# Router logits computed expert-major in one PSUM bank half, copied to SBUF and turned back by transposes, with the top-2 chain moved later on VectorE

A Trainium2 kernel in raw Bass, reviewed for correctness before it was run.

## The reference

~~~python
import numpy as np
import jax
import jax.numpy as jnp
def _softmax(x, axis=-1):
    return jax.nn.softmax(x, axis=axis)
def _gelu(x):
    return jax.nn.gelu(x, approximate=True)
def _silu(x):
    return jax.nn.silu(x)
def _sigmoid(x):
    return jax.nn.sigmoid(x)
def _layernorm(x, axis=-1, eps=1e-05):
    m = jnp.mean(x, axis=axis, keepdims=True)
    v = jnp.var(x, axis=axis, keepdims=True)
    return (x - m) / jnp.sqrt(v + eps)
def _scatter_add(tgt, idx, src, axis=0):
    return tgt.at[idx].add(src)
def _segment_sum(src, seg, n):
    return jax.ops.segment_sum(src, seg, n)
kernel_name = 'mk_xattn_ffn_d1_seqx_r4_22b2cf'
def setup_inputs(seed: int=0):
    np.random.seed(seed)
    _w = jnp.asarray
    def _rec_inputs():
        import jax
        import jax.numpy as jnp
        _rk = jax.random.key(seed)
        x = 7.22e-05 + 1 * jax.random.normal(jax.random.fold_in(_rk, 1), (16, 256, 256), jnp.float32)
        _lenS = 256 - jax.random.randint(jax.random.fold_in(_rk, 7), (16,), 0, max(1, 256 // 4) + 1, jnp.int32)
        _lenS2 = 120 - jax.random.randint(jax.random.fold_in(_rk, 8), (16,), 0, max(1, 120 // 4) + 1, jnp.int32)
        _ctx_1024P = jax.random.normal(jax.random.fold_in(_rk, 11), (16, 16, 256), jnp.float32)
        _ctx_1024c = jax.random.dirichlet(jax.random.fold_in(_rk, 511), 0.3 * jnp.ones((16,), jnp.float32), (16, 120))
        _ctx_1024t = jnp.einsum('bsk,bkd->bsd', _ctx_1024c, _ctx_1024P)
        _ctx_1024t = _ctx_1024t * jax.lax.rsqrt(jnp.mean(jnp.square(_ctx_1024t)) + 1e-12) * 0.953939
        ctx_1024 = 4.13588e-05 + 0.999923 * (_ctx_1024t + 0.3 * jax.random.normal(jax.random.fold_in(_rk, 611), (16, 120, 256), jnp.float32))
        return (x, ctx_1024)
    x, ctx_1024 = _rec_inputs()
    def _L0_xattn_setup():
        import jax, jax.numpy as jnp
        import numpy as np
        import math
        B, SQ, SK, D = (4, 512, 512, 256)
        key = jax.random.key(seed)
        ks = jax.random.split(key, 9)
        s = 1.0 / math.sqrt(D)
        return {'q': jax.random.normal(ks[0], (B, SQ, D), jnp.float32), 'k': jax.random.normal(ks[1], (B, SK, D), jnp.float32), 'v': jax.random.normal(ks[2], (B, SK, D), jnp.float32), 'Wq': jax.random.normal(ks[3], (D, D), jnp.float32) * s, 'bq': jax.random.normal(ks[4], (D,), jnp.float32) * s, 'Wk': jax.random.normal(ks[5], (D, D), jnp.float32) * s, 'bk': jax.random.normal(ks[6], (D,), jnp.float32) * s, 'Wv': jax.random.normal(ks[7], (D, D), jnp.float32) * s, 'bv': jax.random.normal(ks[8], (D,), jnp.float32) * s}
    _L0_xattn_all = _L0_xattn_setup()
    _L0_xattn_in = {k: v for k, v in _L0_xattn_all.items() if k in ('Wq', 'bq', 'Wk', 'bk', 'Wv', 'bv')}
    del _L0_xattn_all
    def _L0_ffn_setup():
        import jax, jax.numpy as jnp
        import numpy as np
        E = 8
        TOP_K = 2
        H = 256
        F = 1024
        LN_EPS = 1e-12
        key = jax.random.key(seed)
        ks = jax.random.split(key, 9)
        s = lambda k, shape, scale: jax.random.normal(k, shape, dtype=jnp.float32) * scale
        return {'hidden_states': s(ks[0], (4, 512, H), 1.0), 'Wr': s(ks[1], (E, H), 0.02), 'br': jnp.zeros((E,), jnp.float32), 'W1': s(ks[2], (E, F, H), 0.02), 'b1': jnp.zeros((E, F), jnp.float32), 'W2': s(ks[3], (E, H, F), 0.02), 'b2': jnp.zeros((E, H), jnp.float32), 'ln_w': jnp.ones((H,), jnp.float32), 'ln_b': jnp.zeros((H,), jnp.float32)}
    _L0_ffn_all = _L0_ffn_setup()
    _L0_ffn_in = {k: v for k, v in _L0_ffn_all.items() if k in ('Wr', 'br', 'W1', 'b1', 'W2', 'b2', 'ln_w', 'ln_b')}
    del _L0_ffn_all
    return {'x': x, 'ctx_1024': ctx_1024, 'L0_xattn_Wq': _L0_xattn_in['Wq'], 'L0_xattn_bq': _L0_xattn_in['bq'], 'L0_xattn_Wk': _L0_xattn_in['Wk'], 'L0_xattn_bk': _L0_xattn_in['bk'], 'L0_xattn_Wv': _L0_xattn_in['Wv'], 'L0_xattn_bv': _L0_xattn_in['bv'], 'L0_ffn_Wr': _L0_ffn_in['Wr'], 'L0_ffn_br': _L0_ffn_in['br'], 'L0_ffn_W1': _L0_ffn_in['W1'], 'L0_ffn_b1': _L0_ffn_in['b1'], 'L0_ffn_W2': _L0_ffn_in['W2'], 'L0_ffn_b2': _L0_ffn_in['b2'], 'L0_ffn_ln_w': _L0_ffn_in['ln_w'], 'L0_ffn_ln_b': _L0_ffn_in['ln_b']}
def reference(x, ctx_1024, L0_xattn_Wq, L0_xattn_bq, L0_xattn_Wk, L0_xattn_bk, L0_xattn_Wv, L0_xattn_bv, L0_ffn_Wr, L0_ffn_br, L0_ffn_W1, L0_ffn_b1, L0_ffn_W2, L0_ffn_b2, L0_ffn_ln_w, L0_ffn_ln_b):
    import jax
    import jax.numpy as jnp
    def _L0_xattn_ref(q, k, v, Wq, bq, Wk, bk, Wv, bv):
        import jax, jax.numpy as jnp
        import numpy as np
        import math
        B, SQ, SK, D = (4, 512, 512, 256)
        qp = jnp.einsum('bsd,ed->bse', q, Wq) + bq
        kp = jnp.einsum('bsd,ed->bse', k, Wk) + bk
        vp = jnp.einsum('bsd,ed->bse', v, Wv) + bv
        scale = 1.0 / jnp.sqrt(jnp.asarray(kp.shape[-1], qp.dtype))
        scores = jnp.einsum('bqd,bkd->bqk', qp, kp) * scale
        attn = jax.nn.softmax(scores, axis=-1)
        return jnp.einsum('bqk,bkd->bqd', attn, vp)
    def _L0_ffn_ref(hidden_states, Wr, br, W1, b1, W2, b2, ln_w, ln_b):
        import jax, jax.numpy as jnp
        import numpy as np
        E = 8
        TOP_K = 2
        H = 256
        F = 1024
        LN_EPS = 1e-12
        bsz, seqlen, h = hidden_states.shape
        x = hidden_states.reshape(-1, h)
        logits = x @ Wr.T + br
        topk_vals, topk_idx = jax.lax.top_k(logits, TOP_K)
        topk_w = jax.nn.softmax(topk_vals, axis=-1)
        out = jnp.zeros_like(x)
        for e in range(E):
            cw = jnp.sum(topk_w * (topk_idx == e), axis=-1)
            y = jax.nn.gelu(x @ W1[e].T + b1[e], approximate=False) @ W2[e].T + b2[e]
            out = out + cw[:, None] * y
        z = out + x
        mu = jnp.mean(z, axis=-1, keepdims=True)
        var = jnp.mean(jnp.square(z - mu), axis=-1, keepdims=True)
        z = (z - mu) * jax.lax.rsqrt(var + LN_EPS) * ln_w + ln_b
        return z.reshape(bsz, seqlen, h)
    x = x + _L0_xattn_ref(_layernorm(x, axis=-1), ctx_1024, ctx_1024, L0_xattn_Wq, L0_xattn_bq, L0_xattn_Wk, L0_xattn_bk, L0_xattn_Wv, L0_xattn_bv)
    x = x + _L0_ffn_ref(_layernorm(x, axis=-1), L0_ffn_Wr, L0_ffn_br, L0_ffn_W1, L0_ffn_b1, L0_ffn_W2, L0_ffn_b2, L0_ffn_ln_w, L0_ffn_ln_b)
    return x
_drawn_inputs = setup_inputs
def setup_inputs(seed=0):
    import zlib
    import numpy as np
    out = dict(_drawn_inputs(seed))
    spreads = {'L0_ffn_br': (0.0, 0.1),
     'L0_ffn_b1': (0.0, 0.676),
     'L0_ffn_b2': (0.0, 0.1),
     'L0_ffn_ln_w': (1.0, 0.2),
     'L0_ffn_ln_b': (0.0, 0.1)}
    factors = {'L0_xattn_bq': 4.64, 'L0_xattn_bk': 8.0}
    for name, (base, spread) in spreads.items():
        noise = np.random.default_rng([zlib.crc32(name.encode()), seed]).standard_normal(out[name].shape)
        drawn = base * np.exp(spread * noise) if base else spread * noise
        out[name] = jnp.asarray(drawn.astype(out[name].dtype))
    for name, factor in factors.items():
        out[name] = (out[name] * factor).astype(out[name].dtype)
    return out
~~~

## The kernel before

This version passed the check below.

Parts that the change does not touch are left out, as marked.

~~~python
from contextlib import ExitStack
import concourse.bass as bass
from concourse import mybir
F32 = mybir.dt.float32
F16 = mybir.dt.float16
BF16 = mybir.dt.bfloat16
I32 = mybir.dt.int32
U32 = mybir.dt.uint32
ALU = mybir.AluOpType
ACT = mybir.ActivationFunctionType
AX = mybir.AxisListType
P = 128
EPS_LN = 1e-5
EPS_FFN = 1e-12
W_SCALE = 64.0
def at_least(eng, sem, n):
    if not (isinstance(n, int) and n <= 0):
        eng.wait_ge(sem, n)
def alone(eng, sem, n, tally):
    if not (isinstance(n, int) and n <= 0):
        eng.wait_ge(sem, n)
        eng.sem_inc(tally, 1)
def build(nc, x, ctx_in, Wq, bq, Wk, bk, Wv, bv, Wr, br, W1, b1, W2, b2, ln_w, ln_b, out):
    NB, SQ, D = x.shape
    SK = ctx_in.shape[1]
    E, FF, _ = W1.shape
    KD = D // P
    KF = FF // P
    TJ = SQ // P
    NT = NB * TJ
    TOK = NB * SQ
    TOPK = 2
    TB = 2
    BT = TB * P
    FULL = TOPK * TOK // BT
    SHORT = E - 1
    BLOCKS = FULL + SHORT
    PER_EXPERT = TOK // P
    FIRST = 4
    PAIR_OF = E * PER_EXPERT // TB
    FAR = 1 << 20
    NOWHERE = 99
    OPEN = (E - 1) * (BT - 1) + SHORT * P
    ON_TIME = 8
    ON_TIME_AT = 11
    HANDED = 5
    UNITS = E * PER_EXPERT + E * TB
    SCALE = float(D) ** -0.5
    assert KD == 2 and TJ == 2 and NB == 2 * E and FULL % 4 == 0 and SHORT % 2 == 1 and SK <= P
    SEATS = E * PER_EXPERT
    tokens_dram = nc.dram_tensor("tokens_dram", (TOK, D + E), F32).ap()
    sums_dram = nc.dram_tensor("sums_dram", (TOK + UNITS * P, D), F32).ap()
# ... lines 53 to 59 left out
    with ExitStack() as stack:
        def sb(name, shape, dt=F32):
            return stack.enter_context(nc.sbuf_tensor(name, shape, dt))
        def sem(name):
            return stack.enter_context(nc.semaphore(name))
        def sem2(name):
            return [sem(f"{name}{i}") for i in range(2)]
        WE = KF * D
# ... lines 68 to 84 left out
        wvt = sb("wvt", [P, KD, D])
        wrt = sb("wrt", [P, KD, E])
        g_col = sb("g_col", [P, KD])
        key_fold = sb("key_fold", [P, KD])
        bv_bc = sb("bv_bc", [P, D])
        br_bc = sb("br_bc", [P, E])
        b1t = sb("b1t", [P, E * KF])
        stage = [sb(f"stage{i}", [P, KF * D]) for i in range(2)]
        late_lo = w2lo[:, (E - 2) * WE:].bitcast(F32)
        late_hi = w2hi[:, (E - 2) * WE:].bitcast(F32)
        wqkv = late_lo[:, 0:3 * KD * D].rearrange("p (w k d) -> p w k d", w=3, k=KD)
        wr_in = late_hi[0:E, 0:D]
# ... lines 97 to 108 left out
        xn2 = [sb(f"xn2_{i}", [P, TJ, D]) for i in range(2)]
        xnt = sb("xnt", [P, KD, SQ])
        work = sb("work", [P, KD * SQ + 2 * KD * SK + 2 * D + 112 + TJ * SK + TJ * P])
        cut = [0]
        def piece(rows, cols):
            cut[0] += cols
            return work[0:rows, cut[0] - cols:cut[0]]
        xn2t = piece(P, KD * SQ).rearrange("p (k q) -> p k q", k=KD)
        ctxt = piece(P, KD * SK).rearrange("p (k s) -> p k s", k=KD)
        kt = piece(P, KD * SK).rearrange("p (k s) -> p k s", k=KD)
        v_sb = [piece(SK, D) for i in range(2)]
        least = sb("least", [P, TJ])
        probs = piece(P, TJ * SK).rearrange("p (j s) -> p j s", j=TJ)
        psum_p = sb("psum_p", [P, TJ])
        rinv = sb("rinv", [P, TJ])
        pt = piece(SK, TJ * P).rearrange("p (j q) -> p j q", j=TJ)
        lg = sb("lg", [P, TJ, E])
        mx = [sb(f"mx{i}", [P, TJ, E]) for i in range(2)]
        ix = sb("ix", [P, TJ, E], U32)
        oh = [sb(f"oh{i}", [P, TJ, TOPK, E]) for i in range(2)]
        chosen = sb("chosen", [P, TJ, E], BF16)
        slot_e = sb("slot_e", [P, TJ, E])
        prod = sb("prod", [P, TJ, TOPK, E])
        slots = sb("slots", [P, TJ * TOPK], I32)
        seat_row = sb("seat_row", [P, TJ * TOPK], I32)
        seat_unit = sb("seat_unit", [P, TJ * TOPK], I32)
        unfilled = [w2hi[:, e * WE + 1536:(e + 1) * WE] for e in range(3)]
        hot_row = [unfilled[0][:, i * P:(i + 1) * P] for i in range(TJ * TOPK)]
        hot_unit = [unfilled[1 + i // 2][:, (i % 2) * SEATS:(i % 2 + 1) * SEATS] for i in range(TJ * TOPK)]
        seat_token = mt[:, :, :].rearrange("p k d -> p (k d)")[:, 0:UNITS].bitcast(I32)
        seat_target = wvt[:, :, :].rearrange("p k d -> p (k d)")[:, 0:UNITS].bitcast(I32)
        gap = sb("gap", [P, TJ])
        gate2 = sb("gate2", [P, TJ, TOPK])
        gate_sum = sb("gate_sum", [P, TJ])
        gate_oh = sb("gate_oh", [P, TJ, TOPK, E])
        cw = [sb(f"cw{i}", [P, TJ, E]) for i in range(2)]
        list_at = sb("list_at", [P, BLOCKS], F16)
        half_full = sb("half_full", [P, PER_EXPERT // TB])
        pair_key = sb("pair_key", [P, PAIR_OF])
        first_seat = sb("first_seat", [P, P], F16)
        own = sb("own", [P, E])
        pair_start = sb("pair_start", [P, 1])
# ... lines 151 to 177 left out
        hhi = stage[1][:, 0:KF * P].bitcast(F16)
        hlo = stage[1][:, KF * P:2 * KF * P].bitcast(F16)
        z_all = w1hi[:, :].bitcast(F32).rearrange("p (b j d) -> p b j d", b=NB, j=TJ)
        w1lo_f = w1lo[:, :].bitcast(F32)
        PAIRS = (NB - ON_TIME) // 2
        PT = 2 * TJ
        st3 = w1lo_f[:, 0:PAIRS * PT * 6].rearrange("p (q t s) -> p q t s", q=PAIRS, t=PT)
        mv3 = w1lo_f[:, 512:512 + PAIRS * PT * 2].rearrange("p (q t s) -> p q t s", q=PAIRS, t=PT)
        nmu3, ve3, scale3, shift3 = (w1lo_f[:, 640 + 64 * i:640 + 64 * i + PAIRS * PT].rearrange("p (q t) -> p q t", q=PAIRS)
                                     for i in range(4))
        bank = [stack.enter_context(nc.psum_tensor(f"bank{i}", [P, 512], F32)) for i in range(8)]
        b_x = bank[0][:, :].rearrange("p (k q) -> p k q", k=KD)
        b_ctxt = bank[1][:, 0:KD * SK].rearrange("p (k s) -> p k s", k=KD)
        b_kt = bank[1][:, 256:256 + KD * SK].rearrange("p (k s) -> p k s", k=KD)
        b_v = bank[2][0:SK, 0:D]
        b_s = bank[3][:, 0:TJ * SK].rearrange("p (j s) -> p j s", j=TJ)
        b_pt = bank[3][0:SK, 256:512].rearrange("p (j q) -> p j q", j=TJ)
        b_o = bank[4][:, :].rearrange("p (j d) -> p j d", j=TJ)
        b_lg = bank[1][:, 512 - TJ * E:].rearrange("p (j e) -> p j e", j=TJ)
        b_w = [bank[5][:, :], bank[6][:, :]]
        b_seats = bank[7][:, 0:SEATS]
        b_rank = bank[7][:, SEATS:SEATS + TJ * E].rearrange("p (j e) -> p j e", j=TJ)
        f_h = bank[0:4]
        f_x = bank[4][:, :].rearrange("p (k q) -> p k q", k=KD)
        t_keys = bank[0][:, 0:PAIR_OF]
        t_marks = bank[1][:, 0:4]
        t_list = bank[2][0:1, 0:BLOCKS]
        f_y = [bank[5 + t][:, 0:D] for t in range(TB)]
        HB = len(f_h)
        SETTLED = (FIRST + SHORT + 1) // 2
        assert ON_TIME_AT + ON_TIME == BLOCKS // 2
        assert 2 * SQ * (NB - ON_TIME - 2) >= BT + OPEN
        for i in range(ON_TIME):
            assert 2 * SQ * (NB - i - 1) >= BT * (BLOCKS - 2 * (ON_TIME_AT + i) + 1) + OPEN
        def tiles(m, p):
            return 1 if isinstance(m, int) and FIRST <= 2 * m + p < FIRST + SHORT else TB
        def landed(m, p):
            if isinstance(m, int):
                return 16 * sum(tiles(i, p) for i in range(m))
            return 16 * TB * m - 16 * len([j for j in range(FIRST, FIRST + SHORT) if j % 2 == p])
        def quarters(j, q):
            return min(HB, 2 * q + 2) if isinstance(j, int) and j == FIRST + SHORT else q + 1
        consts_pool = sem("consts_pool")
        pool_self = sem("pool_self")
# ... lines 222 to 238 left out
        k_mm = sem("k_mm")
        kt_ready = sem("kt_ready")
        v_mm = sem("v_mm")
        v_ready = sem("v_ready")
        xt_mm = sem("xt_mm")
        xnt_ready = sem("xnt_ready")
        s_mm = sem("s_mm")
        max_ready = sem("max_ready")
        exp_ready = sem("exp_ready")
        pt_mm = sem("pt_mm")
        pt_ready = sem("pt_ready")
        o_mm = sem("o_mm")
        x1_ready = sem("x1_ready")
        x2t_mm = sem("x2t_mm")
        xn2t_ready = sem("xn2t_ready")
        lg_mm = sem("lg_mm")
        chosen_ready = sem("chosen_ready")
        rank_mm = sem("rank_mm")
        rank_kept = sem("rank_kept")
        hot_ready = sem("hot_ready")
        seats_mm = sem("seats_mm")
        seats_ready = sem("seats_ready")
        spare_ready = sem("spare_ready")
        table_ready = sem("table_ready")
        table_mm = sem("table_mm")
        b2_loaded = sem2("b2_loaded")
        early_loaded = sem2("early_loaded")
        early_self = sem("early_self")
        early_stats = sem("early_stats")
        early_norm = sem("early_norm")
        early_rn = sem("early_rn")
        early_zn = sem("early_zn")
        early_zw = sem("early_zw")
        early_done = sem("early_done")
        gated = sem("gated")
        cw_stored = sem2("cw_stored")
        gate_kept = sem("gate_kept")
# ... lines 276 to 307 left out
        norm_self = sem("norm_self")
        tally_dve = sem("tally_dve")
        tally_pool = sem("tally_pool")
        stats_self = sem("stats_self")
# ... lines 312 to 315 left out
        N_SMALL = 6
        PEEL = 8
        GROUPS = 3
        LATE = 4
        SLOTS = (1, 3)
        TOPS = 4
        SLOTTED = 4
# ... lines 323 to 354 left out
        def _(sp):
# ... lines 356 to 371 left out
            def load_late(r):
                sp.wait_ge(w_mm, GROUPS * (NB - 1) if r == 0 else GROUPS * NB + 4 * (r - 1))
                e = slice(4 * (r % 2), 4 * (r % 2) + 4)
                if r < 2:
# ... lines 376 to 389 left out
            sp.dma_start(bv_bc[:, :], bv.partition_broadcast(P)).then_inc(small_loaded, 16)
            sp.dma_start(br_bc[:, :], br.partition_broadcast(P)).then_inc(small_loaded, 16)
            load_rows_in(0, 0)
            load_weights(0, 0)
            load_rows_in(0, 1)
            load_weights(0, 1)
            def store_gates(m, p):
                b = 2 * m + p
                sp.wait_ge(gated, b + 1)
                sp.dma_start(tok_v[:, bass.ds(b, 1), :, D:].rearrange("p a j e -> p (a j) e"), cw[p][:, :, :]).then_inc(cw_stored[p], 16)
            def step(t, u, measure, project, attend, renorm, route, publish, after, keep):
                ahead = measure is not None and not (isinstance(t, int) and t < 2)
                if ahead:
# ... lines 403 to 405 left out
                if route is not None:
                    mr, pr = route
                    r = 2 * mr + pr
                    sp.wait_ge(xn2_ready, r + 1)
                    sp.dma_start(tok_v[:, bass.ds(r, 1), :, 0:D].rearrange("p a j d -> p (a j) d"), xn2[pr][:, :, :]).then_inc(xn2_stored[pr], 16)
                    sp.dma_start(sums_v[:, bass.ds(r, 1), :, :].rearrange("p a j d -> p (a j) d"), xn2[pr][:, :, :]).then_inc(xn2_stored[pr], 16)
                if ahead:
                    load_weights(*measure)
# ... lines 414 to 466 left out
        def _(pool):
# ... lines 468 to 507 left out
            def norm(count, mean, var, nmu, ve, half, scale, shift, eps, ready):
# ... lines 509 to 513 left out
                nc.gpsimd.tensor_tensor(shift, nmu, scale, ALU.mult).then_inc(ready, 1)
            def step(t, u, measure, project, attend, renorm, route, publish, after, keep):
                if measure is not None or renorm is not None:
                    w = slice(0 if measure is not None else 1, 2 if renorm is not None else 1)
# ... lines 518 to 522 left out
                if publish is not None:
                    m, p = publish
                    k = 2 * m + p
                    alone(pool, top_self, TOPS * k + TOPS, tally_pool)
                    nc.gpsimd.tensor_tensor(gap[:, :], mx[p][:, :, 1], mx[p][:, :, 0], ALU.subtract).then_inc(gate_diff, 1)
                    alone(pool, gate_exp, k + 1, tally_pool)
                    nc.gpsimd.tensor_scalar(gate_sum[:, :], gap[:, :], 1.0, None, ALU.add).then_inc(gate_self, 1)
# ... lines 530 to 539 left out
                    at_least(pool, cw_stored[p], 16 * m)
                    nc.gpsimd.tensor_tensor(cw[p][:, :, :], gate_oh[:, :, 0, :], gate_oh[:, :, 1, :], ALU.add).then_inc(gated, 1)
            steps(pool, step, 5)
            pool.wait_ge(o_mm, NB)
# ... lines 544 to 640 left out
        def _(pe):
# ... lines 642 to 654 left out
            for c in range(KD):
                nc.tensor.transpose(bank[4][:, c * E:(c + 1) * E], wr_in[:, c * P:(c + 1) * P], ident[0:E, 0:E])
            nc.tensor.transpose(bank[4][:, 64:64 + E * KF], b1_in, ident[0:E * KF, 0:E * KF]).then_inc(setup_mm, 1)
            pe.wait_ge(bq_spread, 1)
            for c in range(KD):
# ... lines 660 to 671 left out
            def transpose_group(t, project, i):
# ... lines 673 to 675 left out
                if starts:
                    pe.wait_ge(w_loaded[p], 16 * (e + 1) if project is not None else 16 * (E + 4 * (second_w + 1)))
                at_least(pe, wlo_ready, n - 1)
                for q in range(4):
# ... lines 680 to 692 left out
            def step(t, u, measure, project, attend, renorm, route, publish, after, keep):
                if attend is not None:
                    ma, pa = attend
                    a = 2 * ma + pa
                    pe.wait_ge(xnt_ready, a + 1)
                    pe.wait_ge(kt_ready, a + 1)
                    pe.wait_ge(v_ready, a + 1)
                    at_least(pe, pt_ready, a)
# ... lines 701 to 705 left out
                if project is not None:
                    m, p = project
                    b = 2 * m + p
                    pe.wait_ge(ctx_loaded[p], 16 * (m + 1))
                    at_least(pe, kt_ready, b)
                    at_least(pe, top_self, TOPS * (b - 4) + 1 if not isinstance(b, int) or b > 3 else 0)
                    for k in range(KD):
                        ins = nc.tensor.transpose(b_ctxt[:, k, :], ctx_sb[p][0:SK, k * P:(k + 1) * P], ident[0:SK, 0:SK])
                    ins.then_inc(ctxt_mm, 1)
                transpose_group(t, project, 0)
                if route is not None:
                    mr, pr = route
                    r = 2 * mr + pr
                    pe.wait_ge(xn2_ready, r + 1)
                    pe.wait_ge(xnt_ready, min(t - 1, NB) if isinstance(t, int) else t - 1)
                    turned(b_x, xn2[pr], x2t_mm)
                if project is not None:
                    pe.wait_ge(ctxt_ready, b + 1)
# ... lines 724 to 739 left out
                    turned(b_x, xn[p], xt_mm)
                if project is not None:
                    for c in range(KD):
                        for k in range(KD):
                            ins = nc.tensor.matmul(b_kt[:, c, :], mt[:, k, c * P:(c + 1) * P], ctxt[:, k, :],
                                                   start=(k == 0), stop=(k == KD - 1))
                    ins.then_inc(k_mm, 1)
                if attend is not None:
                    pe.wait_ge(exp_ready, a + 1)
                    for j in range(TJ):
                        ins = nc.tensor.transpose(b_pt[:, j, :], probs[:, j, :], ident[:, :])
                    ins.then_inc(pt_mm, 1)
                transpose_group(t, project, 1)
                if route is not None:
                    pe.wait_ge(xn2t_ready, r + 1)
                    at_least(pe, kt_ready, b + 1 if project is not None else NB)
                    for j in range(TJ):
                        for k in range(KD):
                            ins = nc.tensor.matmul(b_lg[:, j, :], xn2t[:, k, j * P:(j + 1) * P], wrt[:, k, :],
                                                   start=(k == 0), stop=(k == KD - 1))
                    ins.then_inc(lg_mm, 1)
                if publish is not None:
                    pe.wait_ge(slot_self, SLOTTED * k2 + 1)
                    nc.tensor.matmul(b_rank[:, 0, :], upto[:, :], chosen[:, 0, :], start=False, stop=True, skip_group_check=True)
                    nc.tensor.matmul(b_rank[:, 0, :], ones_bf[:, :], chosen[:, 1, :], start=False, stop=True, skip_group_check=True)
                    nc.tensor.matmul(b_rank[:, 1, :], upto[:, :], chosen[:, 1, :], start=False, stop=True,
                                     skip_group_check=True).then_inc(rank_kept, 1)
                if attend is not None:
                    pe.wait_ge(pt_ready, a + 1)
                    at_least(pe, x1_ready, a)
                    for j in range(TJ):
                        ins = nc.tensor.matmul(b_o[:, j, :], pt[:, j, :], v_sb[pa], start=True, stop=True)
                    ins.then_inc(o_mm, 1)
                transpose_group(t, project, 2)
                if publish is not None:
                    pe.wait_ge(hot_ready, k2 + 1)
                    for i in range(TJ * TOPK):
                        ins = nc.tensor.matmul(b_seats, hot_row[i], hot_unit[i], start=False, stop=True,
                                               skip_group_check=True)
                    ins.then_inc(seats_mm, 1)
                transpose_group(t, project, 3)
            steps(pe, step, 5)
            late_groups(transpose_group, 0, 1)
            pe.wait_ge(table_ready, 1)
            nc.tensor.matmul(t_marks[:, 0:2], before[:, :], marks, start=True, stop=True)
            nc.tensor.matmul(t_marks[:, 2:4], ones_bf[:, :], marks, start=True, stop=True).then_inc(table_mm, 1)
            pe.wait_ge(table_ready, 2)
            nc.tensor.matmul(t_keys, first_seat[:, :], code_h.rearrange("p (i t) -> p i t", t=TB)[:, :, 0],
                             start=True, stop=True).then_inc(table_mm, 1)
# ... lines 789 to 793 left out
            def turn(m, p):
# ... lines 795 to 797 left out
                for k in range(KD):
                    for t in range(tiles(m, p)):
                        ins = nc.tensor.transpose(f_x[:, k, t * P:(t + 1) * P], xg[p][:, t, k * P:(k + 1) * P], ident[:, :])
                ins.then_inc(xg_mm, 1)
            def weights_at(m, p):
                return pe.value_load(woff[0:1, bass.ds(2 * m + p, 1)], min_val=0, max_val=(E - 1) * WE)
            def up(m, p, at, after, beside=None):
                j = 2 * m + p
# ... lines 806 to 849 left out
            LAST = BLOCKS // 2 - 1
# ... lines 851 to 872 left out
            for t in range(TB):
                for c in range(KF):
                    col = bass.ds(at + c * D, D)
                    h = slice((c * TB + t) * P, (c * TB + t + 1) * P)
                    nc.tensor.matmul(f_y[t], hhi[:, h], w2hi[:, col], start=(c == 0), stop=False)
                    nc.tensor.matmul(f_y[t], hhi[:, h], w2lo[:, col], start=False, stop=False)
                    ins = nc.tensor.matmul(f_y[t], hlo[:, h], w2hi[:, col], start=False, stop=(c == KF - 1))
                ins.then_inc(y_mm, HB // TB)
        @block.scalar
        def _(act):
            act.wait_ge(setup_mm, 2)
            for c in range(KD):
                ins = nc.scalar.copy(wvt[:, c, :], bank[2 + c][:, 0:D])
            ins.then_inc(setup_ev, 1)
            act.wait_ge(setup_mm, 3)
            nc.scalar.copy(wrt[:, :, :], bank[4][:, 0:KD * E].rearrange("p (k e) -> p k e", k=KD))
            nc.scalar.copy(b1t[:, :], bank[4][:, 64:64 + E * KF]).then_inc(setup_ev, 1)
            act.wait_ge(setup_mm, 5)
            nc.scalar.activation(key_fold[:, :], bank[5][:, 0:2], ACT.Copy, scale=-SCALE)
# ... lines 892 to 897 left out
            def high_part(t, project, i):
# ... lines 899 to 901 left out
                act.wait_ge(w_mm, n + 1)
                dst = w2hi if second_w else w1hi
                nc.scalar.activation(dst[:, bass.ds(e * WE + g * 512, 512)], b_w[w], ACT.Copy,
                                     scale=W_SCALE).then_inc(whi_ready, 1)
            def normalised(out, batch, u, which, done):
                for j in range(TJ):
                    ins = nc.scalar.activation(out[:, j, :], x1[:, bass.ds(batch, 1), j, :].rearrange("p a d -> p (a d)"),
                                               ACT.Identity, bias=rn[u][:, which, 1, j:j + 1], scale=rn[u][:, which, 0, j:j + 1])
                ins.then_inc(done, 1)
            def step(t, u, measure, project, attend, renorm, route, publish, after, keep):
                if project is not None:
                    m, p = project
                    b = 2 * m + p
                    act.wait_ge(ctxt_mm, b + 1)
                    nc.scalar.copy(ctxt[:, :, :], b_ctxt).then_inc(ctxt_ready, 1)
                if route is not None:
                    mr, pr = route
                    r = 2 * mr + pr
                    act.wait_ge(x2t_mm, r + 1)
                    at_least(act, lg_mm, r)
                    nc.scalar.copy(xn2t[:, :, :], b_x).then_inc(xn2t_ready, 1)
                if attend is not None:
                    ma, pa = attend
                    a = 2 * ma + pa
                    act.wait_ge(max_ready, a + 1)
                    for j in range(TJ):
                        ins = nc.scalar.activation(probs[:, j, :], b_s[:, j, :], ACT.Exp, bias=least[:, j:j + 1],
                                                   scale=-1.0, accum_out=psum_p[:, j:j + 1])
                    ins.then_inc(exp_ready, 1)
                high_part(t, project, 0)
                if project is not None:
                    act.wait_ge(xt_mm, b + 1)
                    nc.scalar.activation(xnt[:, :, :], b_x, ACT.Identity, bias=ones[:, 0:1]).then_inc(xnt_ready, 1)
                if project is not None:
                    act.wait_ge(k_mm, b + 1)
                    for c in range(KD):
                        ins = nc.scalar.activation(kt[:, c, :], b_kt[:, c, :], ACT.Identity, bias=g_col[:, c:c + 1])
                    ins.then_inc(kt_ready, 1)
                if attend is not None:
                    act.wait_ge(pt_mm, a + 1)
                    nc.scalar.copy(pt[:, :, :], b_pt).then_inc(pt_ready, 1)
                high_part(t, project, 1)
                if measure is not None:
                    mn, pn = measure
                    act.wait_ge(rn_ready, t + 1)
                    at_least(act, xt_mm, t - 1)
                    normalised(xn[pn], 2 * mn + pn, u, 0, xn_ready)
                if publish is not None:
                    act.wait_ge(gate_diff, 2 * publish[0] + publish[1] + 1)
                    nc.scalar.activation(gap[:, :], gap[:, :], ACT.Exp).then_inc(gate_exp, 1)
                high_part(t, project, 2)
                if renorm is not None:
                    ms, ps = renorm
                    n = 2 * ms + ps
                    act.wait_ge(rn_ready, t + 1)
                    at_least(act, x2t_mm, n - 1)
                    at_least(act, xn2_stored[ps], 32 * ms)
# ... lines 959 to 964 left out
            def x_high(m, p):
# ... lines 966 to 968 left out
                bt = tiles(m, p) * P
                nc.scalar.copy(xhi[:, :, 0:bt], f_x[:, :, 0:bt]).then_inc(xhi_ready, 1)
            def gelu(m, p, q):
                j = 2 * m + p
# ... lines 973 to 1029 left out
        def _(dve):
# ... lines 1031 to 1039 left out
            chain(nc.vector.tensor_scalar(bqk[:, 0, :], bqk[:, 0, :], 1.0 / D, None, ALU.mult))
            nc.vector.tensor_copy(bq_rep, bqk[:, 0, :].unsqueeze(2).to_broadcast([P, KD, P])).then_inc(bq_spread, 1)
            def low_part(t, project, i):
                if group_of(t, project, i) is None:
                    return
# ... lines 1045 to 1052 left out
            def step(t, u, measure, project, attend, renorm, route, publish, after, keep):
                m, p = project or (0, 0)
                ma, pa = attend or (0, 0)
                mr, pr = route or (0, 0)
                mk, pk = publish or (0, 0)
                b, a, r, k = 2 * m + p, 2 * ma + pa, 2 * mr + pr, 2 * mk + pk
                if attend is not None:
                    dve.wait_ge(s_mm, a + 1)
                    nc.vector.tensor_reduce(least[:, :], b_s, AX.X, ALU.min).then_inc(max_ready, 1)
                measured = [(w, 2 * z[0] + z[1]) for w, z in enumerate((measure, renorm)) if z is not None]
                if measured:
                    at_least(dve, rn_ready, t - 1)
                    if measure is not None:
                        alone(dve, x_loaded[measure[1]], 16 * (measure[0] + 1), tally_dve)
                    if renorm is not None:
                        alone(dve, x1_ready, t - 2, tally_dve)
                    for w, n in measured:
                        for j in range(TJ):
                            ins = nc.vector.bn_stats(st[u][:, w, j, :], rows_of(n, j))
                    ins.then_inc(stats_self, 1)
                if publish is not None:
                    dve.wait_ge(rank_mm, k + 1)
                    nc.vector.tensor_tensor(slot_e[:, :, :], b_rank, slot0[:, :].unsqueeze(1).to_broadcast([P, TJ, E]), ALU.add).then_inc(slot_self, 1)
                    dve.wait_ge(slot_self, SLOTTED * k + 1)
                    nc.vector.tensor_tensor(prod[:, :, :, :], oh[pk][:, :, :, :],
                                            slot_e[:, :, :].unsqueeze(2).to_broadcast([P, TJ, TOPK, E]), ALU.mult).then_inc(slot_self, 1)
                if measured:
                    alone(dve, stats_self, t + 1, tally_dve)
                    for w, n in measured:
                        for j in range(TJ):
                            ins = nc.vector.bn_aggr(mv[u][:, w, j, :], st[u][:, w, j, :])
                    ins.then_inc(stats_ready, 1)
                if publish is not None:
                    dve.wait_ge(slot_self, SLOTTED * k + 2)
                    with nc.allow_low_precision(reason="whole numbers below 2**16"):
                        nc.vector.tensor_reduce(slots[:, :], prod[:, :, :, :].rearrange("p j k e -> p (j k) e"), AX.X, ALU.add).then_inc(slot_self, 1)
                low_part(t, project, 0)
                if publish is not None:
                    dve.wait_ge(slot_self, SLOTTED * k + 3)
                    nc.vector.tensor_scalar(seat_row[:, :], slots[:, :], P - 1, None, ALU.bitwise_and)
                    nc.vector.tensor_scalar(seat_unit[:, :], slots[:, :], P.bit_length() - 1, None, ALU.arith_shift_right).then_inc(slot_self, 1)
                if project is not None:
                    dve.wait_ge(v_mm, b + 1)
                    nc.vector.tensor_tensor(v_sb[p], b_v, bv_bc[0:SK, :], ALU.add).then_inc(v_ready, 1)
                if publish is not None:
                    at_least(dve, seats_mm, k)
                    dve.wait_ge(slot_self, SLOTTED * k + 4)
                    for i in range(TJ * TOPK):
                        nc.vector.tensor_scalar(hot_row[i], seat_iota[:, 0:P], seat_row[:, i:i + 1], None, ALU.is_equal)
                        ins = nc.vector.tensor_scalar(hot_unit[i], seat_iota[:, :], seat_unit[:, i:i + 1],
                                                      codes[:, bass.ds(TJ * k + i // TOPK, 1)], ALU.is_equal, ALU.mult)
                    ins.then_inc(hot_ready, 1)
                if attend is not None:
                    dve.wait_ge(exp_ready, a + 1)
                    nc.vector.reciprocal(rinv[:, :], psum_p[:, :]).then_inc(max_self, 1)
                if route is not None:
                    dve.wait_ge(lg_mm, r + 1)
                    nc.vector.tensor_tensor(lg[:, :, :], b_lg, br_bc[:, :].unsqueeze(1).to_broadcast([P, TJ, E]), ALU.add).then_inc(top_self, 1)
                low_part(t, project, 1)
                if route is not None:
                    alone(dve, top_self, TOPS * r + 1, tally_dve)
                    alone(dve, gated, r - 1, tally_dve)
                    for j in range(TJ):
                        ins = nc.vector.max(mx[pr][:, j, :], lg[:, j, :])
                    ins.then_inc(top_self, 1)
                if attend is not None:
                    dve.wait_ge(o_mm, a + 1)
                    dve.wait_ge(max_self, a + 1)
                    for j in range(TJ):
                        ins = nc.vector.scalar_tensor_tensor(out=rows_of(a, j), in0=b_o[:, j, :], scalar=rinv[:, j:j + 1],
                                                             in1=rows_of(a, j), op0=ALU.mult, op1=ALU.add)
                    ins.then_inc(x1_ready, 1)
                if route is not None:
                    alone(dve, top_self, TOPS * r + 2, tally_dve)
                    for j in range(TJ):
                        ins = nc.vector.max_index(ix[:, j, :], mx[pr][:, j, :], lg[:, j, :])
                    ins.then_inc(top_self, 1)
                low_part(t, project, 2)
                if route is not None:
                    dve.wait_ge(top_self, TOPS * r + 3)
                    nc.vector.tensor_tensor(oh[pr][:, :, :, :], iota8[:, :].unsqueeze(1).unsqueeze(1).to_broadcast([P, TJ, TOPK, E]),
                                            ix[:, :, 0:TOPK].unsqueeze(3).to_broadcast([P, TJ, TOPK, E]), ALU.is_equal).then_inc(top_self, 1)
                if route is not None:
                    dve.wait_ge(top_self, TOPS * r + 4)
                    at_least(dve, rank_kept, r)
                    nc.vector.tensor_tensor(chosen[:, :, :], oh[pr][:, :, 0, :], oh[pr][:, :, 1, :], ALU.add).then_inc(chosen_ready, 1)
                if not isinstance(t, int) or t < NB + 4:
                    low_part(t, project, 3)
            steps(dve, step, 5)
            dve.wait_ge(rank_kept, NB)
            dve.wait_ge(seats_mm, NB)
            nc.vector.tensor_copy(cnt, b_rank[:, 0, :])
            chain(nc.vector.tensor_scalar(units_i, b_rank[:, 0, :], float(P - 1), None, ALU.add))
# ... lines 1146 to 1150 left out
            nc.vector.tensor_tensor(mine, cnt, slot0[:, :], ALU.add)
            chain(nc.vector.tensor_tensor(full_r.rearrange("p (e u) -> p e u", e=E), cnt.unsqueeze(2).to_broadcast([P, E, PER_EXPERT // TB]),
                                          half_full[:, :].unsqueeze(1).to_broadcast([P, E, PER_EXPERT // TB]), ALU.is_gt))
            nc.vector.scalar_tensor_tensor(out=key_a, in0=full_r, scalar=-float(FAR), in1=pair_key[:, :], op0=ALU.mult, op1=ALU.add)
            chain(nc.vector.tensor_tensor(mine, mine, own[:, :], ALU.mult))
# ... lines 1156 to 1166 left out
            chain(nc.vector.scalar_tensor_tensor(out=key_r, in0=t_keys, scalar=float(PAIR_OF), in1=key_a, op0=ALU.mult, op1=ALU.add))
            chain(nc.vector.tensor_tensor(diag, key_r, ident[:, :], ALU.mult))
            chain(nc.vector.tensor_reduce(key_c, diag, AX.X, ALU.add))
            chain(nc.vector.tensor_scalar(less, key_r, key_c, None, ALU.is_lt))
# ... lines 1171 to 1186 left out
            chain(nc.vector.tensor_scalar(eid[0:1, :], e_i, float(E - 1), None, ALU.min))
            nc.vector.tensor_scalar(woff[:, :], eid[0:1, :], float(WE), None, ALU.mult).then_inc(blocks_ready, 1)
            dve.wait_ge(spare_ready, 1)
            chain(nc.vector.scalar_tensor_tensor(out=spare_f[:, 0:SEATS], in0=code_h, scalar=0.0, in1=spare_f[:, 0:SEATS],
# ... lines 1191 to 1228 left out
            def keep_gate(m, p):
                j = 2 * m + p
                e = dve.value_load(eid[0:1, bass.ds(j, 1)], min_val=0, max_val=E - 1)
                dve.wait_ge(gathered[p], landed(m + 1, p))
                dve.wait_ge(y_ready, j - 1) if not (isinstance(j, int) and j < 2) else None
                nc.vector.tensor_copy(gate_now[p][:, 0:tiles(m, p)],
                                      xg[p][:, 0:tiles(m, p), bass.ds(D + e, 1)].rearrange("p t a -> p (t a)")).then_inc(gate_kept, 1)
# ... lines 1236 to 1293 left out
            z = z_now[(ON_TIME - 1) % 2]
            nc.vector.tensor_tensor(z, z, lnw_bc[:, :].unsqueeze(1).to_broadcast([P, TJ, D]), ALU.mult).then_inc(early_zw, 1)
            finish_early(ON_TIME - 1)
            def measure_z(q):
# ... lines 1298 to 1306 left out
            def weigh(b):
                dve.wait_ge(zn_ready, b - ON_TIME + 1)
                nc.vector.tensor_tensor(z_all[:, b, :, :], bank[b - ON_TIME][:, :].rearrange("p (j d) -> p j d", j=TJ),
                                        lnw_bc[:, :].unsqueeze(1).to_broadcast([P, TJ, D]), ALU.mult).then_inc(zw_ready, 1)
            def finish(b):
                dve.wait_ge(zw_ready, b - ON_TIME + 1)
# ... lines 1313 to 1327 left out
_INS = ['x', 'ctx_1024', 'L0_xattn_Wq', 'L0_xattn_bq', 'L0_xattn_Wk', 'L0_xattn_bk', 'L0_xattn_Wv', 'L0_xattn_bv',
        'L0_ffn_Wr', 'L0_ffn_br', 'L0_ffn_W1', 'L0_ffn_b1', 'L0_ffn_W2', 'L0_ffn_b2', 'L0_ffn_ln_w', 'L0_ffn_ln_b']
_OUTS = [((16, 256, 256), 'float32')]
def kernel(**inputs):
# ... lines 1332 to 1337 left out
    for name in _INS:
        a = _np.ascontiguousarray(inputs[name])
        arrays[f"in_{name}_dram"] = a
        args.append(nc.dram_tensor(f"in_{name}_dram", a.shape, _mybir.dt.from_np(a.dtype), kind="ExternalInput").ap())
    for i, (shape, dtype) in enumerate(_OUTS):
        dt = _mybir.dt.from_np(_np.dtype(dtype))
        args.append(nc.dram_tensor(f"out_{i}_dram", shape, dt, kind="ExternalOutput").ap())
# ... lines 1345 to 1349 left out
~~~

## The change

The router product is turned round so that the small `wrt` is the stationary operand and `xn2t` streams through in two wide matmuls, in place of four matmuls that each load a 128-column stationary block for eight output columns. The `[E, SQ]` result goes to the free half of bank 2. ScalarE copies it into a part of `w2hi` that is not filled yet, and two small transposes put it back into `b_lg`. VectorE's bias add and top-2 work move behind the attention residual, so the longer path does not hold up `x1_ready`.

~~~diff
--- before.py
+++ after.py
@@ -131,9 +131,10 @@
         prod = sb("prod", [P, TJ, TOPK, E])
         slots = sb("slots", [P, TJ * TOPK], I32)
         seat_row = sb("seat_row", [P, TJ * TOPK], I32)
         seat_unit = sb("seat_unit", [P, TJ * TOPK], I32)
-        unfilled = [w2hi[:, e * WE + 1536:(e + 1) * WE] for e in range(3)]
+        unfilled = [w2hi[:, e * WE + 1536:(e + 1) * WE] for e in range(4)]
+        lgt = unfilled[3][0:E, :].bitcast(F32)
         hot_row = [unfilled[0][:, i * P:(i + 1) * P] for i in range(TJ * TOPK)]
         hot_unit = [unfilled[1 + i // 2][:, (i % 2) * SEATS:(i % 2 + 1) * SEATS] for i in range(TJ * TOPK)]
         seat_token = mt[:, :, :].rearrange("p k d -> p (k d)")[:, 0:UNITS].bitcast(I32)
         seat_target = wvt[:, :, :].rearrange("p k d -> p (k d)")[:, 0:UNITS].bitcast(I32)
@@ -189,8 +190,9 @@
         b_x = bank[0][:, :].rearrange("p (k q) -> p k q", k=KD)
         b_ctxt = bank[1][:, 0:KD * SK].rearrange("p (k s) -> p k s", k=KD)
         b_kt = bank[1][:, 256:256 + KD * SK].rearrange("p (k s) -> p k s", k=KD)
         b_v = bank[2][0:SK, 0:D]
+        b_lgt = bank[2][0:E, D:D + SQ]
         b_s = bank[3][:, 0:TJ * SK].rearrange("p (j s) -> p j s", j=TJ)
         b_pt = bank[3][0:SK, 256:512].rearrange("p (j q) -> p j q", j=TJ)
         b_o = bank[4][:, :].rearrange("p (j d) -> p j d", j=TJ)
         b_lg = bank[1][:, 512 - TJ * E:].rearrange("p (j e) -> p j e", j=TJ)
@@ -251,8 +253,10 @@
         x1_ready = sem("x1_ready")
         x2t_mm = sem("x2t_mm")
         xn2t_ready = sem("xn2t_ready")
         lg_mm = sem("lg_mm")
+        lgt_mm = sem("lgt_mm")
+        lgt_ready = sem("lgt_ready")
         chosen_ready = sem("chosen_ready")
         rank_mm = sem("rank_mm")
         rank_kept = sem("rank_kept")
         hot_ready = sem("hot_ready")
@@ -751,14 +755,11 @@
                     ins.then_inc(pt_mm, 1)
                 transpose_group(t, project, 1)
                 if route is not None:
                     pe.wait_ge(xn2t_ready, r + 1)
-                    at_least(pe, kt_ready, b + 1 if project is not None else NB)
-                    for j in range(TJ):
-                        for k in range(KD):
-                            ins = nc.tensor.matmul(b_lg[:, j, :], xn2t[:, k, j * P:(j + 1) * P], wrt[:, k, :],
-                                                   start=(k == 0), stop=(k == KD - 1))
-                    ins.then_inc(lg_mm, 1)
+                    for k in range(KD):
+                        ins = nc.tensor.matmul(b_lgt, wrt[:, k, :], xn2t[:, k, :], start=(k == 0), stop=(k == KD - 1))
+                    ins.then_inc(lgt_mm, 1)
                 if publish is not None:
                     pe.wait_ge(slot_self, SLOTTED * k2 + 1)
                     nc.tensor.matmul(b_rank[:, 0, :], upto[:, :], chosen[:, 0, :], start=False, stop=True, skip_group_check=True)
                     nc.tensor.matmul(b_rank[:, 0, :], ones_bf[:, :], chosen[:, 1, :], start=False, stop=True, skip_group_check=True)
@@ -769,8 +770,14 @@
                     at_least(pe, x1_ready, a)
                     for j in range(TJ):
                         ins = nc.tensor.matmul(b_o[:, j, :], pt[:, j, :], v_sb[pa], start=True, stop=True)
                     ins.then_inc(o_mm, 1)
+                if route is not None:
+                    pe.wait_ge(lgt_ready, r + 1)
+                    at_least(pe, kt_ready, b + 1 if project is not None else NB)
+                    for j in range(TJ):
+                        ins = nc.tensor.transpose(b_lg[:, j, :], lgt[:, j * P:(j + 1) * P], ident[0:E, 0:E])
+                    ins.then_inc(lg_mm, 1)
                 transpose_group(t, project, 2)
                 if publish is not None:
                     pe.wait_ge(hot_ready, k2 + 1)
                     for i in range(TJ * TOPK):
@@ -917,9 +924,9 @@
                 if route is not None:
                     mr, pr = route
                     r = 2 * mr + pr
                     act.wait_ge(x2t_mm, r + 1)
-                    at_least(act, lg_mm, r)
+                    at_least(act, lgt_mm, r)
                     nc.scalar.copy(xn2t[:, :, :], b_x).then_inc(xn2t_ready, 1)
                 if attend is not None:
                     ma, pa = attend
                     a = 2 * ma + pa
@@ -939,8 +946,12 @@
                     ins.then_inc(kt_ready, 1)
                 if attend is not None:
                     act.wait_ge(pt_mm, a + 1)
                     nc.scalar.copy(pt[:, :, :], b_pt).then_inc(pt_ready, 1)
+                if route is not None:
+                    act.wait_ge(lgt_mm, r + 1)
+                    at_least(act, lg_mm, r)
+                    nc.scalar.copy(lgt[:, :], b_lgt).then_inc(lgt_ready, 1)
                 high_part(t, project, 1)
                 if measure is not None:
                     mn, pn = measure
                     act.wait_ge(rn_ready, t + 1)
@@ -1104,31 +1115,31 @@
                     ins.then_inc(hot_ready, 1)
                 if attend is not None:
                     dve.wait_ge(exp_ready, a + 1)
                     nc.vector.reciprocal(rinv[:, :], psum_p[:, :]).then_inc(max_self, 1)
-                if route is not None:
-                    dve.wait_ge(lg_mm, r + 1)
-                    nc.vector.tensor_tensor(lg[:, :, :], b_lg, br_bc[:, :].unsqueeze(1).to_broadcast([P, TJ, E]), ALU.add).then_inc(top_self, 1)
                 low_part(t, project, 1)
-                if route is not None:
-                    alone(dve, top_self, TOPS * r + 1, tally_dve)
-                    alone(dve, gated, r - 1, tally_dve)
-                    for j in range(TJ):
-                        ins = nc.vector.max(mx[pr][:, j, :], lg[:, j, :])
-                    ins.then_inc(top_self, 1)
                 if attend is not None:
                     dve.wait_ge(o_mm, a + 1)
                     dve.wait_ge(max_self, a + 1)
                     for j in range(TJ):
                         ins = nc.vector.scalar_tensor_tensor(out=rows_of(a, j), in0=b_o[:, j, :], scalar=rinv[:, j:j + 1],
                                                              in1=rows_of(a, j), op0=ALU.mult, op1=ALU.add)
                     ins.then_inc(x1_ready, 1)
                 if route is not None:
+                    dve.wait_ge(lg_mm, r + 1)
+                    nc.vector.tensor_tensor(lg[:, :, :], b_lg, br_bc[:, :].unsqueeze(1).to_broadcast([P, TJ, E]), ALU.add).then_inc(top_self, 1)
+                low_part(t, project, 2)
+                if route is not None:
+                    alone(dve, top_self, TOPS * r + 1, tally_dve)
+                    alone(dve, gated, r - 1, tally_dve)
+                    for j in range(TJ):
+                        ins = nc.vector.max(mx[pr][:, j, :], lg[:, j, :])
+                    ins.then_inc(top_self, 1)
+                if route is not None:
                     alone(dve, top_self, TOPS * r + 2, tally_dve)
                     for j in range(TJ):
                         ins = nc.vector.max_index(ix[:, j, :], mx[pr][:, j, :], lg[:, j, :])
                     ins.then_inc(top_self, 1)
-                low_part(t, project, 2)
                 if route is not None:
                     dve.wait_ge(top_self, TOPS * r + 3)
                     nc.vector.tensor_tensor(oh[pr][:, :, :, :], iota8[:, :].unsqueeze(1).unsqueeze(1).to_broadcast([P, TJ, TOPK, E]),
                                             ix[:, :, 0:TOPK].unsqueeze(3).to_broadcast([P, TJ, TOPK, E]), ALU.is_equal).then_inc(top_self, 1)
~~~

## The check

The check is the build for the chip, then a run in the instruction-level simulator with its race detector on. The run must end, and the outputs must be finite and agree with the reference within bounds. The ways it can end:

A. it passes
B. a data race: two accesses to the same memory (SBUF, PSUM or DRAM) that nothing orders, a PSUM bank conflict among them
C. a semaphore race: a wait that different increments can meet, or an increment or clear that is not ordered with a wait and can change what the wait sees
D. deadlock or hang: instructions wait on each other for ever, whether the build finds the cycle, the simulator stops, or the run times out
E. NaN or inf turns up in an output or on the way
F. wrong values: finite, but they differ from the reference by more than the check allows
G. a read of memory that was never written or still holds another tile's data, or an access out of bounds
H. the build refuses the kernel: no space, an operand or instruction that the hardware rules do not allow, or a check of the builder such as low-precision accumulation
I. the chip stops the program with an error

## The review, before the run

The stages are read off the waits: at step t, project is b = t-1, attend a = t-2, route r = t-4 and publish k = t-5.

**Bank 2, the least trusted place.** `b_v = bank[2][0:SK, 0:D]` uses columns 0-255. The new `b_lgt = bank[2][0:E, D:D+SQ]` uses columns 256-511. The bytes are disjoint, but both lie in one bank and both include quadrant 0. The Trainium skill's PSUM page says that different engines must not touch one bank and quadrant at once, even at disjoint columns and even for two reads.

Within step t, PE writes `b_v` for batch b and signals `v_mm`. VectorE reads it with `nc.vector.tensor_tensor(v_sb[p], b_v, ...)` and signals `v_ready`. PE then reaches `nc.tensor.matmul(b_lgt, wrt[:, k, :], xn2t[:, k, :], ...)`. The visible PE waits between the two are these:
- `exp_ready` a+1 comes from ScalarE. Its only VectorE ancestor in this step is `max_ready`, the first VectorE instruction of the step, long before the `b_v` read.
- `xn2t_ready` r+1 comes from ScalarE and depends on `x2t_mm` and an older `lgt_mm`.
- `at_least(pe, wlo_ready, n - 1)` in group 1 covers only groups up to n-2, which belong to the previous step.

The wait `pe.wait_ge(v_ready, a + 1)` at the step's start reaches only count b, the previous batch. Count b+1 is first awaited by PE in step t+1. At t=4, for example, b=3 and r=0: PE has seen `v_ready` >= 3, and the read of batch 3 makes it 4. So VectorE's read of `b_v` and PE's write of `b_lgt` are unordered.

ScalarE's `nc.scalar.copy(lgt[:, :], b_lgt)` waits for `lgt_mm` and `lg_mm`, so it is also unordered with that VectorE read. This holds at every step with both project and route, t=4 to 16. Lines 724 to 739 are not shown, but a wait for `v_ready` b+1 directly after the v matmul is unlikely there.

Elsewhere the kernel orders by bank. `at_least(pe, kt_ready, b + 1 ...)` protects `b_kt` before `b_lg` is written. `at_least(pe, pt_ready, a)` protects `b_pt` before `b_s` is written. Bank 2 had one tenant and needed no such guard; now it has two and still has none.

**Bank 2, other directions.** PE waits for `lgt_ready` r+1 in the same step, so the next `b_v` and `b_lgt` writes and the later `t_list` follow ScalarE's read. The v group is closed before `start=True` clears the bank's bits, so no sum is lost.

**Bank 1.** The `kt_ready` wait moved along with the `b_lg` write. VectorE's read of `b_lg` precedes the next `b_ctxt` through `TOPS * (b - 4) + 1`, and b-4 = r-1. In the tail, publish depends on `chosen_ready` of r-1, which follows that read.

**`lgt`.** 512 two-byte columns become 256 F32, equal to SQ. ScalarE waits for `lg_mm` r before overwriting. The place is expert 3's fourth W2 group, which appears to be filled only in the late rounds, behind PE's transposes through `w_mm`. Its lifetime matches `hot_row`.

**`xn2t`.** Reuse is now guarded by `lgt_mm` r, and the wide matmul is the last reader. Safe.

**Deadlock.** PE sends `lgt_mm` before it needs `pt_ready` or `lgt_ready`. ScalarE copies `lgt` before `high_part` 1. VectorE waits for `o_mm` and then `lg_mm`, in PE's order. Groups 2 and 3 need only low parts that VectorE can reach without them. No cycle.

**Counts.** `lgt_mm`, `lgt_ready` and `lg_mm` each rise once per route. `top_self` keeps four increments in the same order. Each new semaphore has one producer.

**Shapes and numerics.** `[128,8]` against `[128,256]` gives `[8,256]`. The `[8,128]` transpose with `ident[0:E, 0:E]` matches the setup transpose of `wr_in`. It is the same F32 contraction, so top-2 should not move.

Chances: A 0.20, B 0.71, C 0.01, D 0.02, E 0.01, F 0.01, G 0.01, H 0.02, I 0.01

Forecast: B

## The result

The version failed with a data race.

~~~text
PsumBankConflict: PSUM bank conflict (core 0): DVE READ(bank2) and the earlier PE WRITE(bank2) both use PSUM bank 2, partitions 0-31, and nothing orders them: the earlier instruction is PE instruction #141 and engine DVE is only synchronized with PE instructions through #125. Two engines may not access one 2048-byte PSUM bank within the same 32-partition quadrant at the same time, reads included and whether or not their bytes overlap (here partitions 0-7 on PE and 0-119 on DVE): the bank is one single-ported RAM per partition and the hardware does not arbitrate. On trn2 the NEFF runs to completion and NRT reports TRAINIUM_NC_ERROR_TYPE_PSUM_COLLISION (NRT_EXEC_COMPLETED_WITH_ERR, code 1004), a colliding read can return corrupted data and a colliding Activation or DVE write is mostly dropped; measured for every pairing of a PE write, an Activation read or write and a DVE read or write in one block, clean across quadrants and across banks. Order the two with a semaphore wait, or put them on different banks. (neuron-cc's scheduler fences such pairs, in a pass concourse does not run; Tile serializes the accesses to each PSUM bank.)
Prior Instruction I-3838 :  PE Matmult out=[dt.float32@bank2_set+256:[[512, 8], [1, 256]]] in=[dt.float32@work_set+256:[[2112, 128], [1, 256]], dt.float32@wrt_set+8:[[16, 128], [1, 8]]] start_tensor_calc=False stop_tensor_calc=True tile_size=(128, 32) tile_position=(0, 0)  update:S[lgt_mm]++1
Current Instruction I-11258 : DVE TensorTensor wait:S[v_mm]>=4 out=[dt.float32@work_set+1248:[[2112, 120], [1, 256]]] in=[dt.float32@bank2_set:[[512, 120], [1, 256]], dt.float32@bv_bc_set:[[256, 120], [1, 256]]] op=AluOpType.add  update:S[v_ready]++1
~~~

## The repair

A later version passed the same check. Against the failing version:

~~~diff
--- before.py
+++ after.py
@@ -750,36 +750,41 @@
                     ins.then_inc(k_mm, 1)
                 if attend is not None:
                     pe.wait_ge(exp_ready, a + 1)
                     for j in range(TJ):
                         ins = nc.tensor.transpose(b_pt[:, j, :], probs[:, j, :], ident[:, :])
                     ins.then_inc(pt_mm, 1)
                 transpose_group(t, project, 1)
                 if route is not None:
                     pe.wait_ge(xn2t_ready, r + 1)
+                    at_least(pe, v_ready, b + 1 if project is not None else NB)
                     for k in range(KD):
                         ins = nc.tensor.matmul(b_lgt, wrt[:, k, :], xn2t[:, k, :], start=(k == 0), stop=(k == KD - 1))
                     ins.then_inc(lgt_mm, 1)
                 if publish is not None:
                     pe.wait_ge(slot_self, SLOTTED * k2 + 1)
                     nc.tensor.matmul(b_rank[:, 0, :], upto[:, :], chosen[:, 0, :], start=False, stop=True, skip_group_check=True)
                     nc.tensor.matmul(b_rank[:, 0, :], ones_bf[:, :], chosen[:, 1, :], start=False, stop=True, skip_group_check=True)
                     nc.tensor.matmul(b_rank[:, 1, :], upto[:, :], chosen[:, 1, :], start=False, stop=True,
                                      skip_group_check=True).then_inc(rank_kept, 1)
                 if attend is not None:
                     pe.wait_ge(pt_ready, a + 1)
                     at_least(pe, x1_ready, a)
+                    if route is not None:
+                        at_least(pe, kt_ready, b + 1 if project is not None else NB)
+                        pe.wait_ge(lgt_ready, r + 1)
                     for j in range(TJ):
                         ins = nc.tensor.matmul(b_o[:, j, :], pt[:, j, :], v_sb[pa], start=True, stop=True)
                     ins.then_inc(o_mm, 1)
                 if route is not None:
-                    pe.wait_ge(lgt_ready, r + 1)
-                    at_least(pe, kt_ready, b + 1 if project is not None else NB)
+                    if attend is None:
+                        pe.wait_ge(lgt_ready, r + 1)
+                        at_least(pe, kt_ready, NB)
                     for j in range(TJ):
                         ins = nc.tensor.transpose(b_lg[:, j, :], lgt[:, j * P:(j + 1) * P], ident[0:E, 0:E])
                     ins.then_inc(lg_mm, 1)
                 transpose_group(t, project, 2)
                 if publish is not None:
                     pe.wait_ge(hot_ready, k2 + 1)
                     for i in range(TJ * TOPK):
                         ins = nc.tensor.matmul(b_seats, hot_row[i], hot_unit[i], start=False, stop=True,
                                                skip_group_check=True)
~~~

## Which parts matter

Each of these was run through the same check:

- only the part of the repair at lines 759 to 759 (from `for k in range(KD):`) of the failing version: passed the check
- only the part of the repair at lines 771 to 771 (from `for j in range(TJ):`) of the failing version: failed with a data race, as before
- only the part of the repair at lines 775 to 776 (from `pe.wait_ge(lgt_ready, r + 1)`) of the failing version: failed with a data race, as before

## Why

**The fault.** The change puts a second tenant into bank 2. `b_v = bank[2][0:SK, 0:D]` already held columns 0-255, and `b_lgt = bank[2][0:E, D:D + SQ]` takes columns 256-511. The bytes are disjoint, but partitions 0-7 of `b_lgt` and 0-119 of `b_v` share quadrant 0. By the message, two engines may not touch one bank and quadrant at the same time, overlapping bytes or not.

**The two instructions.** The earlier one is the second of the two new matmuls. It reads `xn2t` at `work_set+256` and `wrt` at `wrt_set+8`, which is k = 1, writes `bank2_set+256`, and raises `lgt_mm`.

The later one is `nc.vector.tensor_tensor(v_sb[p], b_v, bv_bc[0:SK, :], ALU.add)`. Its wait is `v_mm>=4`, and the code says `dve.wait_ge(v_mm, b + 1)`, so b = 3. Its output offset agrees: 512 + 240 + 240 + 256 = 1248 in `work` is `v_sb[1]`, the odd parity.

**Why nothing orders them.** At this add VectorE waits only for the v product. The message says it is synchronized with PE through #125, while the `b_lgt` matmul is #141. PE has already raised `v_mm` by then and runs on to the new matmul.

Among the printed lines PE's only wait on `v_ready` is `pe.wait_ge(v_ready, a + 1)` at the head of the step, which concerns the batch being attended. The waits for `exp_ready` and `xn2t_ready` on PE's way come from ScalarE, and by the message no wait orders this VectorE add against the matmul. In the reported run VectorE came to its read after PE had written `b_lgt`; nothing forced either order.

Before the change the route product went to `b_lg` in bank 1 behind a `kt_ready` wait. That wait moved along with the `b_lg` write, but it protects bank 1. The new bank-2 write received no guard of its own.

**The repair.** The line that matters is `at_least(pe, v_ready, b + 1 if project is not None else NB)`, directly before the `b_lgt` matmuls. Run alone, it passed the check. PE now holds back until VectorE has read `b_v` of the current batch, or of all NB batches in steps without a project.

This is a cure: it creates the missing order and hides nothing. It also covers ScalarE's `nc.scalar.copy(lgt[:, :], b_lgt)`, which follows `lgt_mm` and hence the VectorE read. In the other direction, PE waits for `lgt_ready` in the same step before it can write the next `b_v`.

**Lines with nothing to do with it.** The waits moved ahead of the `b_o` matmuls, and the `if attend is None:` form after them, each failed with a data race as before. Both places come after the `b_lgt` matmul in PE's order, so no wait there can hold that matmul back. The second part alone also drops the `lgt_ready` and `kt_ready` waits in steps that attend. Its run is reported only as "as before", so no separate fault from dropping them is shown.

**Not settled.** The message shows one pair. Whether the same conflict would be reported at later steps was not run. The lines where PE writes `b_v` are not printed, so placing #125 there is an inference. What the moved waits gain in speed is not shown.

## On a chip

Yes, if the two accesses meet in time: the Trainium skill's PSUM page says the hardware neither arbitrates nor stalls, a PE write against a VectorE read in one bank and quadrant raises `PSUM_COLLISION` (status 1004), and the colliding read mostly returns wrong data, which here would be wrong `v_sb` rows. Nothing shown says whether the two would overlap on a given chip run.

## The review in hindsight

The forecast was right, and the place given the least trust was the place of the fault. The deciding step was to treat bank 2 by bank and quadrant, not by bytes, and then to list PE's waits between the two uses: "The wait `pe.wait_ge(v_ready, a + 1)` at the step's start reaches only count b". The example it worked out, batch 3 with `v_ready` short of 4, is the pair the tool printed, as `v_mm>=4` shows.

The comparison with bank 1's `kt_ready` guard and bank 3's `pt_ready` guard was a good cross-check, since it showed what bank 2 lacked. The review also saw that ScalarE's copy of `b_lgt` was unordered with the same read.

The claim for "every step with both project and route, t=4 to 16" goes further than the tool, which shows one pair. The remark on the unshown lines was marked as a likelihood, and the result bore it out.

## What to carry to other kernels

When a change gives the free columns of a PSUM bank to a new result, list every engine that touches that bank in the same 32-partition quadrants, and find a semaphore wait for each pair. Disjoint columns are no protection, reads included. A wait on an earlier batch's count does not cover the current batch, so put numbers on the count. A guard that moves with an old write protects the old bank; check that the new bank has an order of its own, before the new tenant's first access and again before the old tenant's next one.
